# A change to a kernel

A Trainium2 kernel in Tile. Each change is traced through the code before it is run; then its result is given, and at the end why.

## The inputs

From the reference program:

~~~python
kernel_name = 'mk_gps_d1_gnn_r8_e2eb9b'
~~~

The reference program's inputs, by name, type and shape:

~~~text
x: float32 [6250, 256]
src: int32 [106250]
dst: int32 [106250]
edge_attr_64: float32 [106250, 64]
L0_gnn_u: float32 [64, 128]
L0_gnn_W1: float32 [448, 512]
L0_gnn_b1: float32 [512]
L0_gnn_W2: float32 [512, 256]
L0_gnn_b2: float32 [256]
L0_mix_Wq: float32 [4, 256, 256]
L0_mix_Wk: float32 [4, 256, 256]
L0_mix_Wv: float32 [4, 256, 256]
L0_mix_Wo: float32 [4, 256, 256]
L0_mix_bo: float32 [4, 256]
L0_mix_ln1_g: float32 [4, 256]
L0_mix_ln1_b: float32 [4, 256]
L0_mix_W1: float32 [4, 256, 1024]
L0_mix_b1: float32 [4, 1024]
L0_mix_W2: float32 [4, 1024, 256]
L0_mix_b2: float32 [4, 256]
L0_mix_ln2_g: float32 [4, 256]
L0_mix_ln2_b: float32 [4, 256]
L0_ffn_router_w: float32 [32, 256]
L0_ffn_router_b: float32 [32]
L0_ffn_W1: float32 [32, 256, 64]
L0_ffn_b1: float32 [32, 64]
L0_ffn_W2: float32 [32, 64, 256]
L0_ffn_b2: float32 [32, 256]
~~~

## The kernel

This version passes the check below. Parts that the changes do not touch are left out, as marked.

~~~python
from contextlib import ExitStack
import numpy as np
import concourse.bass as bass
import concourse.tile as tile
from concourse import mybir
from concourse._compat import with_exitstack
from concourse.masks import make_identity
F32 = mybir.dt.float32
I32 = mybir.dt.int32
I16 = mybir.dt.int16
BF16 = mybir.dt.bfloat16
U32 = mybir.dt.uint32
AF = mybir.ActivationFunctionType
ALU = mybir.AluOpType
AX = mybir.AxisListType
PSUM = bass.MemoryType.PSUM
DRAM = bass.MemoryType.DRAM
P = 128
N = 6250
D = 256
E = 106250
DE = 64
NT = (N + P - 1) // P
NG = (N + 511) // 512
HEADS, DH = 8, 32
DEPTH = 4
FF = 1024
NHB = FF // P
GH = 512
NX = 32
XH = 64
EPS = 1e-5
QK_SCALE = DH ** -0.25
ET = (E + P - 1) // P
EB = 4
NEB = (ET + EB - 1) // EB
CB = 1
NTAB = 4
TROWS = 6400
TDUMP = NT * P
SOME = 12
MOST = N // P - 1
XCAP = 50 * P
XCLEAR = 8 * P
NBIG = N // (XCLEAR + 1)
XROW = D + 3
XW = 2 * XH + D + 1
C_G1, C_B1, C_G2, C_B2 = 0, 8, 16, 24
C_F1 = 32
C_GB = 64
C_U = 68
NCOL = 69
@with_exitstack
def graph_layer_kernel(ctx, tc, x, src, srct, edge, cols, rows, rwt, gw1, gw2, wq, wk, wv, wo, w1, w2, xw, out):
    nc = tc.nc
    ctx.enter_context(tc.manual_schedule())
    dram = ctx.enter_context(tc.tile_pool(name="dram", bufs=1, space=DRAM))
    const = ctx.enter_context(tc.tile_pool(name="const", bufs=1))
    psum = ctx.enter_context(tc.tile_pool(name="psum", bufs=6, space=PSUM))
    def bank(dtype=F32):
        return psum.tile([P, 512], dtype, name="mm")
    def bank2():
        return psum.tile([P, 2, 512], F32, name="seg", bufs=2)
    ident = const.tile([P, P], F32, name="ident")
    make_identity(nc, ident)
    eps = const.tile([P, 1], F32, name="eps")
    nc.vector.memset(eps, EPS)
    col = const.tile([P, NCOL], F32, name="col")
    lanes = const.tile([P, P], F32, name="lanes")
    nc.gpsimd.iota(lanes, pattern=[[1, P]], base=0, channel_multiplier=0, allow_small_or_imprecise_dtypes=True)
    first = const.tile([P, NX], F32, name="first")
    nc.gpsimd.iota(first, pattern=[[XCAP, NX]], base=0, channel_multiplier=0, allow_small_or_imprecise_dtypes=True)
    free = const.tile([P, NX], F32, name="free")
    spare = const.tile([1, 1], F32, name="spare")
    idle = const.tile([P, P], BF16, name="idle")
    nc.vector.memset(idle, 0.0)
    tabs = [dram.tile([TROWS, DE + 1], F32, name=f"tab{i}") for i in range(NTAB)]
    near = dram.tile([P, ET], I16, name="near")
    xtab = dram.tile([NX * XCAP, XROW], F32, name="xtab")
    def keep_warm(times):
        ps = bank()
        for _ in range(times):
            nc.tensor.matmul(ps, idle, idle[:, :1].to_broadcast([P, 512]), start=True, stop=True)
    keep_warm(28)
    def group(g):
        i0 = 4 * g
        n = min(4, NT - i0)
        r = min(P, N - i0 * P)
        return i0, n, r, i0 * P, min(512, N - i0 * P)
    def pairs(n):
        return [(j, min(2, n - j)) for j in range(0, n, 2)]
    def row_bcast(pool, i0, n, name):
        t = pool.tile([P, n], F32, name=name)
        nc.sync.dma_start(out=t, in_=rows[:, i0:i0 + n].to_broadcast([P, n]))
# ... lines 95 to 97 left out
    def layernorm(small, n, r, source, dest, keep=None):
        st = small.tile([P, 4, 6], F32, name="st")
# ... lines 100 to 102 left out
        for j in range(n):
            nc.vector.bn_stats(out=st[:r, j, :], in_=source(j))
            nc.vector.bn_aggr(out=mv[:r, j, :], in_=st[:r, j, :])
# ... lines 106 to 110 left out
        for j in range(n):
            nc.vector.tensor_scalar(out=dest(j), in0=source(j), scalar1=mv[:r, j, 0:1], scalar2=rs[:r, j:j + 1],
                                    op0=ALU.subtract, op1=ALU.mult)
# ... lines 114 to 125 left out
    qT = qp.tile([P, 2, N], F32, name="qT")
    M = qp.tile([P, 2, D], F32, name="M")
    with ExitStack() as body:
        small = body.enter_context(tc.tile_pool(name="small", bufs=3))
        state = body.enter_context(tc.tile_pool(name="state", bufs=1))
        wff = body.enter_context(tc.tile_pool(name="wff", bufs=1))
        ffp = body.enter_context(tc.tile_pool(name="ffp", bufs=1))
        X = state.tile([P, NT, D], F32, name="X")
# ... lines 134 to 147 left out
        def attn_out(l, g):
            i0, n, r, t0, cnt = group(g)
            for j0, m in pairs(n):
# ... lines 151 to 155 left out
                xs = X[:r, i0 + j0:i0 + j0 + m, :]
                nc.vector.tensor_tensor(out=xs, in0=ps[:r, :m, :], in1=xs, op=ALU.add)
                nc.vector.tensor_tensor(out=xs, in0=xs, in1=BO[l][:r].unsqueeze(1).to_broadcast([r, m, D]), op=ALU.add)
        def attn_out_first(l):
            i0, n, r, t0, cnt = group(0)
            xs = [X[:r, i0 + j0:i0 + j0 + m, :] for j0, m in pairs(n)]
            for x2 in xs:
                nc.vector.tensor_tensor(out=x2, in0=x2, in1=BO[l][:r].unsqueeze(1).to_broadcast([r, 2, D]), op=ALU.add)
            st = small.tile([P, 4, 6], F32, name="st")
# ... lines 165 to 167 left out
            for (j0, m), x2 in zip(pairs(n), xs):
# ... lines 169 to 174 left out
                for j in range(j0, j0 + m):
                    nc.vector.bn_stats(out=st[:r, j, :], in_=X[:r, i0 + j, :])
                    nc.vector.bn_aggr(out=mv[:r, j, :], in_=st[:r, j, :])
# ... lines 178 to 180 left out
            for j in range(n):
                nc.vector.tensor_scalar(out=Z2[0][j][:r], in0=X[:r, i0 + j, :], scalar1=mv[:r, j, 0:1], scalar2=rs[:r, j:j + 1],
                                        op0=ALU.subtract, op1=ALU.mult)
        def norm2(g):
            i0, n, r, t0, cnt = group(g)
            z = [ffp.tile([P, D], F32, name="z2", bufs=4) for _ in range(n)]
            layernorm(small, n, r, lambda j: X[:r, i0 + j, :], lambda j: z[j][:r])
            Z2[g] = z
        def attn_out_t(l, g):
            i0, n, r, t0, cnt = group(g)
# ... lines 191 to 193 left out
        def ff_in(l, g, middle=None):
            i0, n, r, t0, cnt = group(g)
# ... lines 196 to 198 left out
            for b0 in range(0, NHB, m):
# ... lines 200 to 202 left out
                part = [ps[:, i * P:i * P + cnt] if m > 1 else ps[:, :cnt] for i in range(m)]
                for i in range(m):
                    b = b0 + i
                    for k in range(2):
                        nc.tensor.matmul(part[i], w[:, k, b * P:(b + 1) * P], h[:, k, :cnt], start=(k == 0), stop=(k == 1))
                for i in range(m):
                    hid = ffp.tile([P, 512], F32, name="hid", bufs=NHB)
                    c = C_F1 + l * NHB + b0 + i
                    nc.scalar.activation(hid[:, :cnt], part[i], AF.Gelu, bias=col[:, c:c + 1], scale=1.0)
                    HID[g].append(hid)
        def ff_bias(l, g):
            i0, n, r, t0, cnt = group(g)
            xs = X[:r, i0:i0 + n, :]
            nc.vector.tensor_tensor(out=xs, in0=xs, in1=B2[l][:r].unsqueeze(1).to_broadcast([r, n, D]), op=ALU.add)
        def ff_out(l, g, bias=True, then=None):
            i0, n, r, t0, cnt = group(g)
            hid, w = HID.pop(g), FFW["w2", l]
            for j0, m in pairs(n):
# ... lines 221 to 225 left out
                xs = X[:r, i0 + j0:i0 + j0 + m, :]
                nc.vector.tensor_tensor(out=xs, in0=ps[:r, :m, :], in1=xs, op=ALU.add)
                if bias:
                    nc.vector.tensor_tensor(out=xs, in0=xs, in1=B2[l][:r].unsqueeze(1).to_broadcast([r, m, D]), op=ALU.add)
                if then is not None:
                    then(j0, m)
        with ExitStack() as mix:
            wqp = mix.enter_context(tc.tile_pool(name="wqp", bufs=1))
            ap = mix.enter_context(tc.tile_pool(name="ap", bufs=1))
            ep = mix.enter_context(tc.tile_pool(name="ep", bufs=2))
            WQ = {}
            def load_x(g):
                i0, n, r, t0, cnt = group(g)
                nc.sync.dma_start(out=X[:r, i0:i0 + n, :], in_=node_rows(x, i0, n, r))
# ... lines 240 to 250 left out
            def norms_a(g):
                i0, n, r, t0, cnt = group(g)
                st = small.tile([P, 4, 6], F32, name="st")
                mv = small.tile([P, 4, 2], F32, name="mv")
                sd = small.tile([P, 4], F32, name="sd")
                for j in range(n):
                    nc.vector.bn_stats(out=st[:r, j, :], in_=X[:r, i0 + j, :])
                    nc.vector.bn_aggr(out=mv[:r, j, :], in_=st[:r, j, :])
                nc.scalar.activation(sd[:r, :n], mv[:r, :n, 1], AF.Sqrt, bias=eps[:r], scale=1.0)
                LN[g] = mv, sd
            def norms_b(g):
                i0, n, r, t0, cnt = group(g)
# ... lines 263 to 266 left out
                nc.vector.tensor_tensor(out=v1[:r, :n], in0=mv[:r, :n, 1], in1=rs[:r, :n], op=ALU.mult)
                nc.vector.tensor_tensor(out=v1[:r, :n], in0=v1[:r, :n], in1=rs[:r, :n], op=ALU.mult)
                nc.scalar.activation(v1[:r, :n], v1[:r, :n], AF.Sqrt, bias=eps[:r], scale=1.0)
                for j in range(n):
                    nc.vector.tensor_scalar(out=X[:r, i0 + j, :], in0=X[:r, i0 + j, :], scalar1=mv[:r, j, 0:1],
                                            scalar2=rs[:r, j:j + 1], op0=ALU.subtract, op1=ALU.mult)
# ... lines 273 to 275 left out
                for j in range(n):
                    nc.scalar.activation(z[:r, j, :], X[:r, i0 + j, :], AF.Copy, scale=rs1[:r, j:j + 1])
# ... lines 278 to 281 left out
            nc.scalar.activation(wgt, expo, AF.Exp, scale=float(np.log(3.0)))
            norms_a(0)
            norms_b(0)
            srcf = ep.tile([P, ET], F32, name="srcf", bufs=1)
            nc.sync.dma_start(out=srcf.bitcast(I32), in_=src)
            for g in range(3, NG):
                load_x(g)
            nc.vector.tensor_copy(srcf, srcf.bitcast(I32))
            wide = qT[:, 1, N - ET:].bitcast(I32)
            half = qT[:, 1, N - 2 * ET:N - ET].bitcast(I16)[:, :ET]
            nc.sync.dma_start(out=wide, in_=srct.rearrange("o (p t) -> (o p) t", p=P))
            near_row = near.rearrange("(o p) t -> o (p t)", o=1)
            dumpi = ep.tile([P, 1], I32, name="dumpi", bufs=1)
# ... lines 295 to 297 left out
            nc.vector.tensor_scalar(out=twice, in0=wgt, scalar1=2.0, scalar2=None, op0=ALU.mult)
            ebuf = [ep.tile([P, CB * EB, DE + 2], F32, name=f"edge{i}", bufs=1) for i in range(4)]
            for t in ebuf:
                nc.vector.memset(t[:, :, DE:DE + 1], 1.0)
                nc.vector.tensor_copy(t[:, :, DE + 1:], wgt.unsqueeze(1).to_broadcast([P, CB * EB, 1]))
# ... lines 303 to 310 left out
            def clear(e):
                nc.sync.dma_start(out=xtab[e * XCAP:e * XCAP + XCLEAR, :].rearrange("(p r) c -> p r c", p=P),
                                  in_=zero[:, :XROW].unsqueeze(1).to_broadcast([P, XCLEAR // P, XROW]))
            EDGE, ALL, EQ, SUM, PART = {}, {}, {}, {}, {}
            steps = {"load": 0, "match": 0, "split": 0, "sum": 0, "add": 0}
            def edge_load():
# ... lines 317 to 324 left out
                nc.sync.dma_start(out=al[:, :m].rearrange("p m e -> p (m e)"),
                                  in_=near_row[:, t0 * P:(t0 + m) * P].to_broadcast([P, m * P]))
# ... lines 327 to 330 left out
            def edge_match():
# ... lines 332 to 338 left out
                nc.vector.tensor_tensor(out=eq[:, :m], in0=ALL.pop(b)[:, :m],
                                        in1=srcf[:, t0:t0 + m].unsqueeze(2).to_broadcast([P, m, P]), op=ALU.is_equal)
# ... lines 341 to 343 left out
            def edge_split():
# ... lines 345 to 350 left out
                rest = ep.tile([P, EB, DE], F32, name="rest", bufs=3)
                nc.vector.tensor_tensor(out=rest[:, :m], in0=e[:, :m, :DE], in1=upper(e[:, :m, :DE]), op=ALU.subtract)
                low = ep.tile([P, EB, DE], BF16, name="low", bufs=3)
                nc.vector.tensor_tensor(out=low[:, :m], in0=rest[:, :m], in1=upper(rest[:, :m]), op=ALU.subtract)
                PART[b] = upper(rest), low
# ... lines 356 to 371 left out
            def edge_add():
# ... lines 373 to 379 left out
                nc.vector.tensor_scalar(out=a[:, :m], in0=s[:, :m, DE + 1], scalar1=twice, scalar2=dump, op0=ALU.is_ge, op1=ALU.mult)
                row = ep.tile([P, EB], I32, name="row", bufs=4)
                nc.vector.tensor_tensor(out=row[:, :m], in0=srcf[:, t0:t0 + m], in1=a[:, :m], op=ALU.max)
                for i in range(m):
                    nc.gpsimd.indirect_dma_start(
                        out=tabs[i], out_offset=bass.IndirectOffsetOnAxis(ap=row[:, i:i + 1], axis=0),
                        in_=s[:, i, :DE + 1], in_offset=None, compute_op=ALU.add)
# ... lines 387 to 393 left out
            def edges(times=1):
                for _ in range(times):
                    edges_sum()
                    edges_match()
            HT1, EK, QS, KT = {}, {}, {}, {}
            ctxt = {}
            def norm1(g):
                i0, n, r, t0, cnt = group(g)
                z = ap.tile([P, 4, D], F32, name="z1", bufs=3)
                layernorm(small, n, r, lambda j: X[:r, i0 + j, :], lambda j: z[:r, j, :])
                Z1[g] = z
            def norm1_part(g, j0, m):
                i0, n, r, t0, cnt = group(g)
                if j0 == 0:
                    Z1[g] = ap.tile([P, 4, D], F32, name="z1", bufs=3)
                layernorm(small, m, r, lambda j: X[:r, i0 + j0 + j, :], lambda j: Z1[g][:r, j0 + j, :])
            def norm1_t(l, g):
                i0, n, r, t0, cnt = group(g)
                HT1[g] = ap.tile([P, 2, 512], F32, name="hT1") if g + 1 < NG else ffp.tile([P, 2, 512], F32, name="hT2")
                transposed(HT1[g], [Z1[g][:, j, :] for j in range(n)], n, r, cnt, C_G1 + 2 * l, C_B1 + 2 * l)
            def keys(l, g, then=None):
                i0, n, r, t0, cnt = group(g)
# ... lines 416 to 418 left out
                for b in range(2):
# ... lines 420 to 423 left out
                    nc.vector.tensor_reduce(out=gm[:, b:b + 1], in_=ps[:, :cnt], axis=AX.X, op=ALU.max)
# ... lines 425 to 436 left out
                nc.vector.tensor_scalar(out=nb, in0=mx, scalar1=-QK_SCALE, scalar2=None, op0=ALU.mult)
# ... lines 438 to 446 left out
                if g:
                    nc.vector.tensor_tensor(out=ctxt["l"], in0=ctxt["l"], in1=alpha, op=ALU.mult)
# ... lines 449 to 453 left out
            def queries(l, g, which):
                i0, n, r, t0, cnt = group(g)
# ... lines 456 to 463 left out
                if g + 1 < NG:
# ... lines 465 to 469 left out
                nc.vector.tensor_reduce(out=qm[:r, :mh], in_=qp, axis=AX.X, op=ALU.max)
                nc.vector.tensor_tensor(out=q[:r, :mh], in0=qp, in1=qm[:r, :mh].unsqueeze(2).to_broadcast([r, mh, DH]),
# ... lines 472 to 474 left out
            def queries_norm(g, which):
                q, mh = QS[g, which]
                r = group(g)[2]
                sm = small.tile([P, 2 * HEADS], F32, name="sm")
                nc.vector.tensor_reduce(out=sm[:r, :mh], in_=q[:r, :mh], axis=AX.X, op=ALU.add)
                nc.vector.reciprocal(sm[:r, :mh], sm[:r, :mh])
                nc.vector.tensor_tensor(out=q[:r, :mh], in0=q[:r, :mh],
                                        in1=sm[:r, :mh].unsqueeze(2).to_broadcast([r, mh, DH]), op=ALU.mult)
# ... lines 483 to 486 left out
            def keys_t(g):
                i0, n, r, t0, cnt = group(g)
# ... lines 489 to 498 left out
            def queries_t(g, blocks=(0, 1), between=None):
                i0, n, r, t0, cnt = group(g)
# ... lines 501 to 512 left out
            def context(g, blocks=(0, 1)):
                i0, n, r, t0, cnt = group(g)
# ... lines 515 to 523 left out
                else:
                    for b in blocks:
                        nc.vector.scalar_tensor_tensor(out=ctxt["C"][:, b], in0=ctxt["C"][:, b], scalar=alpha[:, b:b + 1],
                                                       in1=ps[:, b], op0=ALU.mult, op1=ALU.add)
# ... lines 528 to 531 left out
            def context_last(l, fill):
                g = NG - 1
                i0, n, r, t0, cnt = group(g)
# ... lines 535 to 538 left out
                for b in range(2):
                    nc.vector.tensor_scalar(out=C[:, b], in0=C[:, b], scalar1=alpha[:, b:b + 1], scalar2=rl[:, b:b + 1],
                                            op0=ALU.mult, op1=ALU.mult)
                ps = [bank()[:, :D] for _ in range(2)]
                for b in range(2):
                    nc.tensor.matmul(ps[b], kt[b][:r, :P], Z1[g][:r, 0, :], start=True, stop=True)
                    nc.vector.scalar_tensor_tensor(out=C[:, b], in0=ps[b], scalar=rl[:, b:b + 1], in1=C[:, b],
                                                   op0=ALU.mult, op1=ALU.add)
                GT = ap.tile([P, 512], F32, name="kt", bufs=2).rearrange("p (k c) -> p k c", k=2)
                gc, bc = C_G1 + 2 * l, C_B1 + 2 * l
                for b in range(2):
                    pt = [bank()[:, :P] for _ in range(2)]
                    for k in range(2):
                        nc.tensor.transpose(pt[k], C[:, b, k * P:(k + 1) * P], ident)
                    nc.scalar.activation(GT[:, 0, b * P:(b + 1) * P], pt[0], AF.Identity, bias=col[:, bc:bc + 1],
                                         scale=col[:, gc:gc + 1])
                    nc.vector.tensor_scalar(out=GT[:, 1, b * P:(b + 1) * P], in0=pt[1], scalar1=col[:, gc + 1:gc + 2],
                                            scalar2=col[:, bc + 1:bc + 2], op0=ALU.mult, op1=ALU.add)
                    if b == 0:
                        fill[0]()
                CT = ap.tile([P, 512], F32, name="ek", bufs=2)[:, :2 * P].rearrange("p (b c) -> p b c", b=2)
                for b in range(2):
                    pv = bank()[:, :P]
                    for k in range(2):
                        nc.tensor.matmul(pv, WQ[l][:, k, 2 * D + b * P:2 * D + (b + 1) * P], GT[:, k, b * P:(b + 1) * P],
                                         start=(k == 0), stop=(k == 1))
                    nc.vector.tensor_tensor(out=CT[:, b], in0=pv, in1=heads, op=ALU.mult)
                for b in range(2):
                    ps = bank()
                    nc.tensor.matmul(ps[:, :D], CT[:, b], FFW["wo", l][:, b, :], start=True, stop=True)
                    nc.scalar.copy(M[:, b], ps[:, :D])
                fill[1]()
            norm1_t(0, 0)
            norms_a(1)
            clear_tabs()
            load_wo(0)
            load_bo(0)
            load_w1(0)
            load_w2(0)
            for g in range(NG - 1):
                if g:
                    keys_t(g - 1)
# ... lines 581 to 587 stand in the diff
                        queries_t(g - 1)
                    queries(0, g, 0)
                    queries(0, g, 1)
                keys(0, g, then=rest)
                for i in range(2):
                    queries_norm(g, i)
                if g:
                    context(g - 1)
                if g == 1:
                    nc.vector.tensor_copy(half, wide)
# ... lines 598 to 611 stand in the diff
                g = NG - 2
                queries_t(g, (0,), between=lambda: keys_t(g + 1))
                context_last(l, (lambda: (queries_norm(g + 1, 0), queries_t(g, (1,))), lambda: queries_t(g + 1)))
            keys(0, NG - 1, then=lambda: queries(0, NG - 1, 0))
            context(NG - 2)
            last_steps(0)
            for l in range(DEPTH - 1):
                attn_out_first(l)
                load_wqkv(l + 1)
                attn_out(l, 1)
                attn_out_t(l, 0)
                edges()
                norm2(1)
                load_wo(l + 1)
                for g in range(NG - 1):
                    def middle():
                        if g == 1:
                            norm2(2)
                        edges()
                        ff_bias(l, g)
                    ff_in(l, g, middle=middle)
                    edges()
                    attn_out_t(l, g + 1)
                    if g:
                        context_t(g - 1)
                    if 0 < g < NG - 2:
                        attn_out(l, g + 2)
                        norm2(g + 2)
                    elif g:
                        load_bo(l + 1)
                    def then(j0, m):
                        norm1_part(g, j0, m)
                        if j0 == 0:
                            edges()
                    ff_out(l, g, bias=False, then=then)
                    if l * (NG - 1) + g < NX:
                        clear(l * (NG - 1) + g)
                    if g:
                        edges_match()
                        context(g - 1)
                    else:
                        attn_out(l, 2)
                        edges_match()
                    norm1_t(l + 1, g)
                    edges_sum()
                    if g + 2 < NG:
# ... lines 658 to 664 stand in the diff
                load_w1(n)
                ff_bias(l, g + 1)
                keys_t(g)
                queries(n, g, 0)
                queries(n, g, 1)
                queries_norm(g, 0)
                ff_out(l, g + 1, bias=False)
                load_w2(n)
                norm1(g + 1)
                queries_norm(g, 1)
                context(g, (0,))
                norm1_t(n, g + 1)
                context(g, (1,))
                keys(n, g + 1, then=lambda: queries(n, g + 1, 0))
                if n + 1 == DEPTH:
                    while steps["add"] < NEB:
                        edges()
                last_steps(n)
            l = DEPTH - 1
        with ExitStack() as gs:
            gw = gs.enter_context(tc.tile_pool(name="gw", bufs=1, reuse_waits="tile"))
            gp = gs.enter_context(tc.tile_pool(name="gp", bufs=1, reuse_waits="tile"))
            gwx = gw.tile([P, 2, GH], F32, name="gwx")
            gwe = gw.tile([P, GH], F32, name="gwe")
            gwu = gw.tile([P, GH], F32, name="gwu")
            gwo = gw.tile([P, GH // P, D], F32, name="gwo")
            gb2 = row_bcast(gw, 2 * DEPTH * D, D, "gb2")
            rb = row_bcast(gw, (2 * DEPTH + 1) * D, NX, "rb")
            rw = gw.tile([P, 2, NX], F32, name="rw")
# ... lines 694 to 700 left out
            before = gw.tile([P, P], BF16, name="before")
            nc.gpsimd.memset(before, 1.0)
            nc.gpsimd.affine_select(out=before, in_=before, compare_op=ALU.is_gt, fill=0.0, base=0,
# ... lines 704 to 706 left out
            nc.vector.tensor_copy(free, first)
            down = gw.tile([P, NX], F32, name="down")
            nc.vector.tensor_scalar(out=down, in0=lanes[:, :NX], scalar1=-1.0, scalar2=float(NX), op0=ALU.mult, op1=ALU.add)
            number = gw.tile([P, NT], I32, name="number")
            nc.gpsimd.iota(number, pattern=[[P, NT]], base=0, channel_multiplier=1)
            XT, ZX, AGG, GT, GHID, ROWS, OH = {}, {}, {}, {}, {}, {}, {}
            def graph_load(g):
                i0, n, r, t0, cnt = group(g)
# ... lines 715 to 726 left out
            def graph_in(g):
                i0, n, r, t0, cnt = group(g)
                xt, tb = XT[g]
                zx = [gp.tile([P, D], F32, name="zx", bufs=4) for _ in range(n)]
                layernorm(small, n, r, lambda j: xt[:r, j, :], lambda j: zx[j][:r])
                nc.vector.tensor_tensor(out=tb[:r, :n, 0:2], in0=tb[:r, :n, 0:2], in1=tb[:r, :n, 2:4], op=ALU.add)
                nc.vector.tensor_tensor(out=tb[:r, :n, 0], in0=tb[:r, :n, 0], in1=tb[:r, :n, 1], op=ALU.add)
                rc = small.tile([P, 4], F32, name="rc")
                nc.vector.tensor_scalar(out=rc[:r, :n], in0=tb[:r, :n, 0, DE], scalar1=1.0, scalar2=None, op0=ALU.max)
                nc.vector.reciprocal(rc[:r, :n], rc[:r, :n])
                ag = tb.rearrange("p j i c -> p j (i c)")
                for h in (1, 0):
                    nc.vector.tensor_tensor(out=ag[:r, :n, h * DE:(h + 1) * DE], in0=ag[:r, :n, :DE],
                                            in1=rc[:r, :n].unsqueeze(2).to_broadcast([r, n, DE]), op=ALU.mult)
                ZX[g], AGG[g] = zx, ag
            def graph_hidden_t(g):
                i0, n, r, t0, cnt = group(g)
                xT = gp.tile([P, 2, 512], F32, name="xT")
                transposed(xT, ZX.pop(g), n, r, cnt)
                ag = AGG.pop(g)
                ps = bank()
                for j in range(n):
                    nc.tensor.transpose(ps[:, j * P:j * P + r], ag[:r, j, :2 * DE], ident[:r, :r])
                aT = gp.tile([P, 512], F32, name="aT")
                nc.vector.tensor_copy(aT[:, :cnt], ps[:, :cnt])
                GT[g] = xT, aT
            def graph_hidden(g):
                i0, n, r, t0, cnt = group(g)
# ... lines 755 to 771 left out
            def graph_rest(g):
                i0, n, r, t0, cnt = group(g)
                xt, _ = XT.pop(g)
                xs = X[:r, i0:i0 + n, :]
                nc.vector.tensor_tensor(out=xs, in0=xs, in1=gb2[:r].unsqueeze(1).to_broadcast([r, n, D]), op=ALU.add)
                nc.vector.tensor_tensor(out=xs, in0=xs, in1=xt[:r, :n, :], op=ALU.add)
            def graph_rows(g, j0, m, ps):
                i0, n, r, t0, cnt = group(g)
                if j0 == 0:
                    rows = gp.tile([P, n, XROW], F32, name="rows" if n > 1 else "rows1")
                    ROWS[g] = rows, gp.tile([P, 4, D], F32, name="z3")
                    nc.vector.tensor_copy(rows[:r, :n, D].bitcast(I32), number[:r, i0:i0 + n])
                rows, z = ROWS[g]
                nc.vector.tensor_tensor(out=rows[:r, j0:j0 + m, :D], in0=ps[:r, :m, :], in1=X[:r, i0 + j0:i0 + j0 + m, :],
                                        op=ALU.add)
                layernorm(small, m, r, lambda j: rows[:r, j0 + j, :D], lambda j: z[:r, j0 + j, :],
                          keep=rows[:, j0:j0 + m, D + 1:])
            def graph_out(g, which=(0, 1)):
                i0, n, r, t0, cnt = group(g)
# ... lines 791 to 798 left out
            def per_expert(r, n, a):
                return a[:r].unsqueeze(1).to_broadcast([r, n, NX])
            def choose_t(g):
                i0, n, r, t0, cnt = group(g)
                rows, z = ROWS[g]
                GT["z", g] = zT = gp.tile([P, 2, 512], F32, name="zT")
                transposed(zT, [z[:, j, :] for j in range(n)], n, r, cnt)
            def choose(g):
                i0, n, r, t0, cnt = group(g)
# ... lines 808 to 812 left out
                def per_node(a):
                    return a[:r, :n].unsqueeze(2).to_broadcast([r, n, NX])
# ... lines 815 to 817 left out
                nc.vector.tensor_reduce(out=best[:r, :n], in_=lg[:r, :n], axis=AX.X, op=ALU.max)
                nc.vector.tensor_tensor(out=lg[:r, :n], in0=lg[:r, :n], in1=per_node(best), op=ALU.is_equal)
                nc.vector.tensor_tensor(out=lg[:r, :n], in0=lg[:r, :n], in1=per_expert(r, n, down), op=ALU.mult)
                nc.vector.tensor_reduce(out=best[:r, :n], in_=lg[:r, :n], axis=AX.X, op=ALU.max)
                oh = gp.tile([P, 4, NX], BF16, name="oh")
                nc.vector.tensor_tensor(out=oh[:r, :n], in0=per_expert(r, n, down), in1=per_node(best), op=ALU.is_equal)
                OH[g] = oh, lg, best
            def route(g):
                i0, n, r, t0, cnt = group(g)
                rows, z = ROWS.pop(g)
# ... lines 828 to 831 left out
                for j in range(n - 1):
                    nc.tensor.matmul(ps[:r, j + 1:], ones[:r, :r], oh[:r, j:j + 1].to_broadcast([r, n - 1 - j, NX]),
# ... lines 834 to 836 left out
                nc.vector.tensor_tensor(out=lg[:r, :n], in0=ps[:r], in1=per_expert(r, n, free), op=ALU.add)
                nc.vector.tensor_tensor(out=free, in0=tot, in1=free, op=ALU.add)
                nc.vector.tensor_tensor(out=lg[:r, :n], in0=lg[:r, :n], in1=oh[:r, :n], op=ALU.mult)
                nc.vector.tensor_reduce(out=best[:r, :n], in_=lg[:r, :n], axis=AX.X, op=ALU.add)
                to = small.tile([P, 4], I32, name="to")
                nc.vector.tensor_copy(to[:r, :n], best[:r, :n])
                for j in range(n):
                    st = nc.gpsimd.indirect_dma_start(
                        out=xtab, out_offset=bass.IndirectOffsetOnAxis(ap=to[:r, j:j + 1], axis=0),
                        in_=rows[:r, j, :], in_offset=None)
                    tc.declare_no_dep(st.ins, group="xtab", reason="rows of other nodes")
                    tc.add_to_no_dep_group("xtab", st.ins)
                    nc.gpsimd.memset(spare, 0.0)
# ... lines 850 to 857 left out
            graph_in(0)
            for g in range(NG - 1):
                ff_in(l, g)
                if g:
                    graph_in(g)
                attn_out_t(l, g + 1)
                if g:
                    graph_out(g - 1)
                graph_hidden_t(g)
                graph_load(g + 1)
                ff_out(l, g)
                graph_rest(g)
                if g:
                    choose_t(g - 1)
                else:
                    graph_bias()
                if g + 2 < NG:
                    attn_out(l, g + 2)
                    norm2(g + 2)
                if g:
                    choose(g - 1)
                if g + 3 == NG:
                    attn.close()
                    tw = ctx.enter_context(tc.tile_pool(name="tw", bufs=1, side="right", reuse_waits="tile"))
                    for e in range(NX // 2):
                        expert_weights(e)
                    hbuf = [tw.tile([P, 2 * P], F32, name=f"xh{i}") for i in range(2)]
                    for t in hbuf:
                        nc.gpsimd.memset(t[XH:, :], 0.0)
                        nc.gpsimd.memset(t[XH:XH + 1, :], 1.0)
                    mine2 = tw.tile([P, 4], F32, name="mine2")
                    nc.gpsimd.iota(mine2[:, :2], pattern=[[1, 2]], base=0, channel_multiplier=2, allow_small_or_imprecise_dtypes=True)
                    nc.gpsimd.iota(mine2[:, 2:3], pattern=[[0, 1]], base=0, channel_multiplier=1, allow_small_or_imprecise_dtypes=True)
                    tok = tw.tile([P, 2 * NX + MOST], I32, name="tok")
                    nc.gpsimd.iota(tok, pattern=[[0, 2 * NX + MOST]], base=N, channel_multiplier=0)
# ... lines 893 to 907 stand in the diff
            graph_rest(g)
            ps = bank().rearrange("p (j d) -> p j d", j=2)
            for b, h in enumerate(HID.pop(g)):
                nc.tensor.matmul(ps[:r, 0, :], h[:, :r], FFW["w2", l][:, b, :], start=(b == 0), stop=False)
            choose_t(g - 1)
            choose(g - 1)
            for b, h in enumerate(GHID[g]):
                nc.tensor.matmul(ps[:r, 0, :], h[:, :r], gwo[:, b, :], start=False, stop=(b == GH // P - 1))
            route(g - 1)
            graph_rows(g, 0, 1, ps)
            keep_warm(9)
            choose_t(g)
            keep_warm(1)
            choose(g)
            keep_warm(6)
            route(g)
            keep_warm(24)
    mp = ctx.enter_context(tc.tile_pool(name="mp", bufs=1, reuse_waits="tile"))
    ld = ctx.enter_context(tc.tile_pool(name="ld", bufs=3, reuse_waits="tile"))
    count = mp.tile([P, NX], F32, name="count")
    nc.vector.tensor_tensor(out=count, in0=free, in1=first, op=ALU.subtract)
    used = mp.tile([P, NX, 2], I32, name="used")
    for t in range(2):
        nc.vector.tensor_scalar(out=used[:, :, t], in0=count, scalar1=mine2[:, t:t + 1], scalar2=None, op0=ALU.is_gt)
# ... lines 932 to 947 stand in the diff
    nc.vector.tensor_scalar(out=sel, in0=ends, scalar1=mine, scalar2=None, op0=ALU.is_le)
    nc.vector.tensor_reduce(out=which, in_=sel, axis=AX.X, op=ALU.add)
    nc.vector.tensor_scalar(out=which, in0=which, scalar1=float(NX - 1), scalar2=None, op0=ALU.min)
    nc.vector.tensor_scalar(out=sel, in0=lanes[:, :NX], scalar1=which, scalar2=None, op0=ALU.is_equal)
    skip = mp.tile([P, NX], F32, name="skip")
    nc.vector.tensor_tensor(out=skip, in0=ends, in1=more, op=ALU.subtract)
    at = mp.tile([P, 4], F32, name="at")
    nc.vector.tensor_tensor(out=skip, in0=skip, in1=sel, op=ALU.mult)
    nc.vector.tensor_reduce(out=at[:, 0:1], in_=skip, axis=AX.X, op=ALU.add)
    nc.vector.tensor_tensor(out=at[:, 0:1], in0=mine, in1=at[:, 0:1], op=ALU.subtract)
    nc.vector.tensor_scalar(out=at[:, 0:1], in0=at[:, 0:1], scalar1=2.0, scalar2=float(P), op0=ALU.add, op1=ALU.mult)
    nc.vector.tensor_tensor(out=sel, in0=sel, in1=count, op=ALU.mult)
    nc.vector.tensor_reduce(out=at[:, 2:3], in_=sel, axis=AX.X, op=ALU.add)
    nc.vector.tensor_tensor(out=at[:, 2:3], in0=at[:, 2:3], in1=at[:, 0:1], op=ALU.subtract)
    nc.vector.scalar_tensor_tensor(out=at[:, 1:2], in0=at[:, 2:3], scalar=0.0, in1=at[:, 0:1], op0=ALU.is_gt, op1=ALU.mult)
    of = mp.tile([P, 3], I32, name="of")
    nc.vector.tensor_copy(of[:, 0:1], which)
    nc.vector.scalar_tensor_tensor(out=of[:, 1:2], in0=which, scalar=float(XCAP), in1=at[:, 1:2], op0=ALU.mult, op1=ALU.add)
    nc.vector.tensor_copy(of[:, 2:3], ends[:, NX - 1:])
    used2 = mp.tile([P, MOST], I32, name="used2")
    ps = bank()
# ... lines 969 to 1006 stand in the diff
        nc.sync.dma_start(out=XW2[s], in_=xw[bass.ds(e, 1), :, :].rearrange("o p c -> (o p) c"))
    def other_load(s):
        t = ld.tile([P, XROW], F32, name="xg", bufs=SOME)
        a = nc.values_load(of[s:s + 1, 1:2], engines=[nc.sync.engine], min_val=0, max_val=NX * XCAP - P, skip_runtime_bounds_check_because="the table holds no other")
        nc.sync.dma_start(out=t, in_=xtab[bass.ds(a, P), :])
        XG["more", s] = t.unsqueeze(1)
    def parts(s):
        if isinstance(s, tuple):
            i = s[1]
            return 1, XW2[i], used2[:, i:i + 1], tok[:, 2 * NX + i:2 * NX + i + 1]
        return 2, XWT[s], used[:, s], tok[:, 2 * s:2 * s + 2]
    def expert_z(s):
        n, w, mask, to = parts(s)
        xg = XG[s]
        Z[s] = z = ld.tile([P, 2, D], F32, name="z")
        for t in range(n):
            nc.vector.tensor_scalar(out=z[:, t], in0=xg[:, t, :D], scalar1=xg[:, t, D + 1:D + 2], scalar2=xg[:, t, D + 2:D + 3],
                                    op0=ALU.subtract, op1=ALU.mult)
        nc.vector.copy_predicated(out=to, mask=mask, data=xg[:, :, D].bitcast(I32))
    def expert_t(s):
        n = parts(s)[0]
        z = Z.pop(s)
        ps = bank().rearrange("p (k c) -> p k c", k=2)
        for t in range(n):
            zv = z[:, t].rearrange("p (c k) -> p c k", k=2)
            for k in range(2):
                nc.tensor.transpose(ps[:, k, t * P:(t + 1) * P], zv[:, :, k], ident)
        ZT[s] = zT = ld.tile([P, 2, 2 * P], F32, name="zT")
        nc.scalar.copy(zT[:, :, :n * P], ps[:, :, :n * P])
    def expert_hidden(s, turn):
        n, w, mask, to = parts(s)
        zT = ZT.pop(s)
        ps = bank()
        for k in range(2):
            nc.tensor.matmul(ps[:XH, :n * P], w[:, k * XH:(k + 1) * XH], zT[:, k, :n * P], start=(k == 0), stop=(k == 1))
        h = hbuf[turn % 2]
        nc.scalar.activation(h[:XH, :n * P], ps[:XH, :n * P], AF.Relu, bias=w[:XH, XW - 1:], scale=1.0)
        HX[s] = h
    def expert_out(s):
        n, w, mask, to = parts(s)
        xg = XG.pop(s)
        h = HX.pop(s)
        ps = bank().rearrange("p (t d) -> p t d", t=2)
        for t in range(n):
            nc.tensor.matmul(ps[:, t], h[:, t * P:(t + 1) * P], w[:, 2 * XH:2 * XH + D], start=True, stop=True)
        o = ld.tile([P, 2, D], F32, name="o", bufs=8)
        nc.vector.scalar_tensor_tensor(out=o[:, :n], in0=ps[:, :n], scalar=0.0, in1=xg[:, :, :D], op0=ALU.max, op1=ALU.add)
        for t in range(n):
            st = nc.gpsimd.indirect_dma_start(out=out, out_offset=bass.IndirectOffsetOnAxis(ap=to[:, t:t + 1], axis=0),
# ... lines 1056 to 1061 stand in the diff
        expert_z(slots[0])
        for s in range(m + 2):
            if s + 1 < m:
                expert_z(slots[s + 1])
            if s < m:
                expert_t(slots[s])
            if 1 <= s < m + 1:
                expert_hidden(slots[s - 1], s - 1)
            if s >= 2:
                expert_out(slots[s - 2])
            if between is not None:
                between(s)
    def loads(s):
        if s == 0:
# ... lines 1076 to 1082 stand in the diff
    left = nc.values_load(of[0:1, 2:3], min_val=0, max_val=MOST)
    with tc.If(left > SOME):
        def ahead(s):
            i = SOME + 6 + s
            if i < MOST:
                other_weights(i)
                other_load(i)
        for i in range(SOME, SOME + 6):
            other_weights(i)
            other_load(i)
        experts([("more", i) for i in range(SOME, MOST)], ahead)
def _laid_out(i):
    src = np.concatenate([i["src"], np.full(P * ET - E, N, i["src"].dtype)]).reshape(P, ET)
    edge = i["edge_attr_64"]
    edge = np.concatenate([edge, np.zeros((P * ET - E, DE), edge.dtype)]).reshape(P, ET, DE)
    def cols(a):
        return np.asarray(a).reshape(-1, P).T
    col = np.concatenate([cols(i[f"L0_mix_{n}"]) for n in ("ln1_g", "ln1_b", "ln2_g", "ln2_b", "b1")]
                         + [cols(i["L0_gnn_b1"]), cols(i["L0_gnn_u"][0])], axis=1)
    row = np.concatenate([np.asarray(i[n]).reshape(-1)
                          for n in ("L0_mix_bo", "L0_mix_b2", "L0_gnn_b2", "L0_ffn_router_b")])[None]
    b1 = np.asarray(i["L0_ffn_b1"])
    xw2 = np.concatenate([i["L0_ffn_W2"], i["L0_ffn_b2"][:, None, :]], axis=1)
    xw2 = np.concatenate([xw2, np.concatenate([b1, np.zeros((NX, 1), b1.dtype)], axis=1)[:, :, None]], axis=2)
    xw2 = np.concatenate([xw2, np.zeros((NX, P - XH - 1, D + 1), b1.dtype)], axis=1)
    xw = np.concatenate([np.asarray(i["L0_ffn_W1"]).reshape(NX, P, 2 * XH), xw2], axis=2)
    return {
        "x": i["x"], "src": src, "srct": src.T.reshape(1, -1), "edge": edge, "cols": col, "rows": row, "rwt": np.asarray(i["L0_ffn_router_w"]).T,
        "gw1": i["L0_gnn_W1"], "gw2": i["L0_gnn_W2"], "wq": i["L0_mix_Wq"], "wk": i["L0_mix_Wk"], "wv": i["L0_mix_Wv"],
        "wo": i["L0_mix_Wo"], "w1": i["L0_mix_W1"], "w2": i["L0_mix_W2"], "xw": xw,
    }
def kernel(**inputs):
# ... lines 1115 to 1122 left out
    args.append(nc.dram_tensor("out_x", (N, D), F32, kind="ExternalOutput").ap())
# ... lines 1124 to 1127 left out
~~~

## The check

Each version is built for the chip and then run in the instruction-level simulator with its race detector on. The run must end, and the outputs must be finite and agree with the reference within bounds. A version can fail by a data race, a semaphore race, a deadlock, NaN or inf, wrong values, a read of memory that it has not written, or a refusal by the build. The simulator fills memory that was never written with NaN and refuses most reads of bytes that still belong to an earlier tile. Tile gives a tile its slot at its first write; tiles of one tag take their slots in the order in which the code first writes them, while other ready work may be reordered; a deadlock over slots is found when the kernel is built.

## Change 1, to the kernel above

~~~diff
--- before.py
+++ after.py
@@ -581,7 +581,7 @@
                 else:
                     keep_warm(6)
                 norms_b(g + 1)
-                if g + 2 < NG:
+                if g and g + 2 < NG:
                     norms_a(g + 2)
                 def rest():
                     if g:
@@ -598,14 +598,15 @@
                     nc.sync.dma_start(out=near, in_=half)
                     edge_load()
                     edge_load()
-                elif g == 3:
+                elif g == 5:
                     edge_match()
                     edge_split()
                     edge_load()
+                elif g == 7:
                     edge_match()
                     edge_split()
-                elif g > 3:
-                    edges()
+                if g == 0:
+                    norms_a(2)
                 norm1_t(0, g + 1)
             keys_t(NG - 2)
             def last_steps(l):
@@ -658,7 +659,7 @@
                         qk(l + 1, g)
                     else:
                         keys(l + 1, g)
-                    edges(2 - g % 2)
+                    edges(1 if g % 4 == 3 else 2)
                 g = NG - 2
                 n = l + 1
                 ff_in(l, g + 1)
@@ -893,15 +894,16 @@
                 elif g + 2 == NG:
                     for e in range(NX // 2, NX):
                         expert_weights(e)
+                if g + 2 == NG:
+                    graph_in(g + 1)
                 graph_hidden(g)
                 if g:
                     route(g - 1)
             g = NG - 1
             r = group(g)[2]
             ff_in(l, g)
-            graph_in(g)
+            graph_hidden_t(g)
             graph_out(g - 1, (0,))
-            graph_hidden_t(g)
             graph_hidden(g)
             graph_out(g - 1, (1,))
             ff_bias(l, g)
@@ -932,16 +934,50 @@
     XG, Z, ZT, HX = {}, {}, {}, {}
     for e in range(NX):
         XG[e] = mp.tile([P, 2, XROW], F32, name=f"xg{e}")
-        nc.sync.dma_start(out=XG[e], in_=xtab[e * XCAP:e * XCAP + 2 * P, :].rearrange("(p t) c -> p t c", t=2))
+        st = nc.sync.dma_start(out=XG[e], in_=xtab[e * XCAP:e * XCAP + 2 * P, :].rearrange("(p t) c -> p t c", t=2))
+        tc.add_to_no_dep_group("xg", st.ins)
+    one_row = mp.tile([P, NX], F32, name="one_row")
+    nc.vector.memset(one_row, 1.0)
     mine = mine2[:, 2:3]
+    big = mp.tile([P, NX], F32, name="big")
+    nth = mp.tile([P, NX], F32, name="nth")
+    nc.vector.tensor_scalar(out=big, in0=count, scalar1=float(XCLEAR), scalar2=None, op0=ALU.is_gt)
+    nc.vector.tensor_tensor_scan(out=nth, data0=one_row, data1=big, initial=0.0, op0=ALU.mult, op1=ALU.add)
+    each = mp.tile([P, NBIG, NX], F32, name="each")
+    part = mp.tile([P, NBIG, NX], F32, name="part")
+    full = [P, NBIG, NX]
+    nc.vector.tensor_tensor(out=each, in0=nth.unsqueeze(1).to_broadcast(full),
+                            in1=lanes[:, 1:NBIG + 1].unsqueeze(2).to_broadcast(full), op=ALU.is_equal)
+    nc.vector.tensor_tensor(out=each, in0=each, in1=big.unsqueeze(1).to_broadcast(full), op=ALU.mult)
+    own = mp.tile([P, NBIG], F32, name="own")
+    row = mp.tile([P, NBIG], F32, name="row")
+    nc.vector.tensor_tensor(out=part, in0=each, in1=count.unsqueeze(1).to_broadcast(full), op=ALU.mult)
+    nc.vector.tensor_reduce(out=own, in_=part, axis=AX.X, op=ALU.add)
+    nc.vector.tensor_tensor(out=part, in0=each, in1=free.unsqueeze(1).to_broadcast(full), op=ALU.mult)
+    nc.vector.tensor_reduce(out=row, in_=part, axis=AX.X, op=ALU.add)
+    rest = mp.tile([P, NBIG], I32, name="rest")
+    nc.vector.tensor_scalar(out=rest, in0=own, scalar1=-1.0, scalar2=None, op0=ALU.mult)
+    nc.vector.tensor_scalar(out=rest, in0=rest, scalar1=P - 1, scalar2=None, op0=ALU.bitwise_and)
+    nc.vector.tensor_scalar(out=own, in0=rest, scalar1=mine, scalar2=float(1 << 21), op0=ALU.is_le, op1=ALU.mult)
+    nc.vector.tensor_tensor(out=row, in0=row, in1=own, op=ALU.add)
+    blank = mp.tile([P, XROW], F32, name="blank")
+    nc.gpsimd.memset(blank, 0.0)
+    rows_i = mp.tile([P, NBIG], I32, name="rows_i")
+    nc.vector.tensor_scalar(out=rows_i, in0=row, scalar1=mine, scalar2=None, op0=ALU.add)
+    for k in range(NBIG):
+        st = nc.gpsimd.indirect_dma_start(out=xtab, out_offset=bass.IndirectOffsetOnAxis(ap=rows_i[:, k:k + 1], axis=0),
+                                          in_=blank, in_offset=None, bounds_check=NX * XCAP - 1, oob_is_err=False)
+        tc.declare_no_dep(st.ins, group="blank", reason="rows of other experts")
+        tc.declare_no_dep(st.ins, group="xg", reason="rows of each expert's first two tiles")
+        tc.declare_no_dep(st.ins, group="xtab", reason="rows of nodes")
+        tc.add_to_no_dep_group("blank", st.ins)
+        nc.gpsimd.memset(spare, 0.0)
     more_i = mp.tile([P, NX], I32, name="more_i")
     nc.vector.tensor_scalar(out=more_i, in0=count, scalar1=float(P - 1), scalar2=None, op0=ALU.add)
     nc.vector.tensor_scalar(out=more_i, in0=more_i, scalar1=7, scalar2=None, op0=ALU.arith_shift_right)
     more = mp.tile([P, NX], F32, name="more")
     nc.vector.tensor_scalar(out=more, in0=more_i, scalar1=-2.0, scalar2=0.0, op0=ALU.add, op1=ALU.max)
     ends = mp.tile([P, NX], F32, name="ends")
-    one_row = mp.tile([P, NX], F32, name="one_row")
-    nc.vector.memset(one_row, 1.0)
     nc.vector.tensor_tensor_scan(out=ends, data0=one_row, data1=more, initial=0.0, op0=ALU.mult, op1=ALU.add)
     which = mp.tile([P, 1], F32, name="which")
     sel = mp.tile([P, NX], F32, name="sel")
@@ -969,38 +1005,6 @@
     nc.tensor.transpose(ps[:, :MOST], at[:MOST, 2:3].to_broadcast([MOST, P]), ident[:MOST, :MOST])
     nc.vector.tensor_scalar(out=used2, in0=ps[:, :MOST], scalar1=mine, scalar2=None, op0=ALU.is_gt)
     keep_warm(20)
-    big = mp.tile([P, NX], F32, name="big")
-    nth = mp.tile([P, NX], F32, name="nth")
-    nc.vector.tensor_scalar(out=big, in0=count, scalar1=float(XCLEAR), scalar2=None, op0=ALU.is_gt)
-    nc.vector.tensor_tensor_scan(out=nth, data0=one_row, data1=big, initial=0.0, op0=ALU.mult, op1=ALU.add)
-    each = mp.tile([P, NBIG, NX], F32, name="each")
-    part = mp.tile([P, NBIG, NX], F32, name="part")
-    full = [P, NBIG, NX]
-    nc.vector.tensor_tensor(out=each, in0=nth.unsqueeze(1).to_broadcast(full),
-                            in1=lanes[:, 1:NBIG + 1].unsqueeze(2).to_broadcast(full), op=ALU.is_equal)
-    nc.vector.tensor_tensor(out=each, in0=each, in1=big.unsqueeze(1).to_broadcast(full), op=ALU.mult)
-    own = mp.tile([P, NBIG], F32, name="own")
-    row = mp.tile([P, NBIG], F32, name="row")
-    nc.vector.tensor_tensor(out=part, in0=each, in1=count.unsqueeze(1).to_broadcast(full), op=ALU.mult)
-    nc.vector.tensor_reduce(out=own, in_=part, axis=AX.X, op=ALU.add)
-    nc.vector.tensor_tensor(out=part, in0=each, in1=free.unsqueeze(1).to_broadcast(full), op=ALU.mult)
-    nc.vector.tensor_reduce(out=row, in_=part, axis=AX.X, op=ALU.add)
-    rest = mp.tile([P, NBIG], I32, name="rest")
-    nc.vector.tensor_scalar(out=rest, in0=own, scalar1=-1.0, scalar2=None, op0=ALU.mult)
-    nc.vector.tensor_scalar(out=rest, in0=rest, scalar1=P - 1, scalar2=None, op0=ALU.bitwise_and)
-    nc.vector.tensor_scalar(out=own, in0=rest, scalar1=mine, scalar2=float(1 << 21), op0=ALU.is_le, op1=ALU.mult)
-    nc.vector.tensor_tensor(out=row, in0=row, in1=own, op=ALU.add)
-    blank = mp.tile([P, XROW], F32, name="blank")
-    nc.gpsimd.memset(blank, 0.0)
-    rows_i = mp.tile([P, NBIG], I32, name="rows_i")
-    nc.vector.tensor_scalar(out=rows_i, in0=row, scalar1=mine, scalar2=None, op0=ALU.add)
-    def blank_rows():
-        for k in range(NBIG):
-            st = nc.gpsimd.indirect_dma_start(out=xtab, out_offset=bass.IndirectOffsetOnAxis(ap=rows_i[:, k:k + 1], axis=0),
-                                              in_=blank, in_offset=None, bounds_check=NX * XCAP - 1, oob_is_err=False)
-            tc.declare_no_dep(st.ins, group="blank", reason="rows of other experts")
-            tc.add_to_no_dep_group("blank", st.ins)
-            nc.gpsimd.memset(spare, 0.0)
     def other_weights(s):
         XW2[s] = ld.tile([P, XW], F32, name="w", bufs=SOME)
         e = nc.values_load(of[s:s + 1, 0:1], engines=[nc.sync.engine], min_val=0, max_val=NX - 1, skip_runtime_bounds_check_because="the table holds no other")
@@ -1056,6 +1060,7 @@
                                               in_=o[:, t], in_offset=None, bounds_check=N - 1, oob_is_err=False)
             tc.declare_no_dep(st.ins, group="out", reason="rows of other nodes")
             tc.add_to_no_dep_group("out", st.ins)
+            nc.gpsimd.memset(spare, 0.0)
     XW2 = {}
     def experts(slots, between=None):
         m = len(slots)
@@ -1076,7 +1081,6 @@
             for i in range(SOME):
                 other_weights(i)
         elif s == 12:
-            blank_rows()
             for i in range(SOME):
                 other_load(i)
     experts(list(range(NX)) + [("more", i) for i in range(SOME)], loads)
~~~

### Trace

1. The diff, in order.
   - First loop: `norms_a(2)` leaves its place at g=0 and reappears just before `norm1_t(0, 1)` (tags st, mv, sd of `small`).
   - Edge work: match/split/load goes to g==5, match/split to g==7, and the `edges()` for g>3 go.
   - Depth loop: `edges(2 - g % 2)` becomes `edges(1 if g % 4 == 3 else 2)`.
   - Graph tail: `graph_in(NG-1)` moves into trip g=NG-2; `graph_hidden_t` moves ahead of `graph_out(g - 1, (0,))`.
   - Expert head: the XG loads join group "xg". The `big … rows_i` block and the blanking scatters move up, with no-dep declarations against "xg" and "xtab". `one_row` moves up.
   - `expert_out` gains `nc.gpsimd.memset(spare, 0.0)`; `blank_rows()` leaves `loads`.

2. Does `norms_b(2)` still find its statistics? NG = 6761//512 = 13, so g runs 0..11. Before the loop: `norms_a(0)`, `norms_b(0)`, `norms_a(1)`. Trip 0 runs `norms_b(1)`, later `norms_a(2)`. Trip 1 runs `norms_b(2)` then `norms_a(3)`. Trip 10 runs `norms_a(12)`, and trip 11 runs `norms_b(12)` with no further `norms_a`. The three `small` slots hold fewer live statistics at g=0 than before.

3. Is the edge pipeline's sequence intact? Old: load, load (g=1), match, split, load, match, split (g=3), then 8 `edges()` at g=4..11. New: load, load (g=1), match, split, load (g=5), match, split (g=7). When the prologue ends, the state is what the old code had just after g==3, so `ALL.pop(b)` sees the same order and the `ebuf` rotation is unchanged in order.

4. Does the source of the neighbour list survive the delay? `wide` and `half` lie in qT columns from 6250 − 2·831 = 4588, reused by late query groups. They are copied to DRAM at g==1 by `nc.sync.dma_start(out=near, in_=half)`, and the loads read `near`, not qT. Delaying matches therefore touches no qT bytes.

5. Are all blocks still added? ET = 831, NEB = 208. If the depth-loop call runs for g=0..11, the old sum is 18 per layer and the new is 9·2 + 3·1 = 21, three more per layer, nine in all against the eight removed. Per layer there is one `edges()` first, then four single steps per g. New total is 3·(1+48+21) = 210, old 8 + 3·67 = 209. Both exceed 208, as do the old matches at 2+209, so the step functions must already tolerate calls past the end (their guards are left out). The closing line is `while steps["add"] < NEB: edges()`, which finishes any remainder before `last_steps(n)` in the final layer, so graph loads come after every add.

6. Does `graph_in(12)` in trip g=11 find its inputs? In that trip `graph_load(g + 1)` precedes it, so XT[12] exists. `graph_hidden_t(11)` has already popped ZX[11] and AGG[11]; the four `zx` slots have had their transposes issued, and group 12 needs one tile (n=1, r=106). `graph_rest(11)` popped XT[11]; XT[12] stays until `graph_rest(12)`. OH[10] is live across this point, from `choose(10)` to `route(10)`; `graph_in` takes zx, rc and layernorm tiles, and no printed tag collides. No slot waits on a later instruction.

7. `graph_hidden_t(12)` before `graph_out(11, (0,))`: it writes `xT` and `aT`, last read by `graph_hidden(11)` in the previous trip. It does not write GHID, which `graph_out(11)` reads. `graph_hidden(12)` still falls between the two `graph_out` halves as before. Its own inputs, ZX[12] and AGG[12], come from step 6. The key GT[12] is set before `graph_hidden(12)`.

8. Names in the moved block: `count`, `free`, `lanes`, `mine` and `one_row` are all written before use; `one_row` is memset before both scans. Tile shapes and count in `mp` are unchanged. Operands are the same DVE instructions as before. `blank` is memset on GpSimd before the scatters that source it, and that dependency is not waived.

9. Is blanking without order against the XG loads safe? XG e reads rows e·6400 to e·6400+255. Blanking acts only where `big` is set, count > 1024. Its start is `free` = first + count, at least 1025 rows in. Lanes with `rest <= mine` get 1<<21 added, beyond `bounds_check` (204799) and dropped. For an absent k, each is zero, so own=0, rest=0, and all 128 lanes go out of bounds. With count 1100: 1152−1100 = 52, lanes 0..51 write rows 1100..1151. Disjoint from the loads.

10. And against node scatters ("xtab")? Nodes occupy rows below `free`; the blank rows start at `free`. They are disjoint too, and row length 1036 bytes is above the 512 B under which the Trainium skill's DMA page says a read-modify-write occurs. The cleared range is rows 0..1023, also apart.

11. Does `other_load` lose an order? It reads `xtab` on sync after the blanks in program order, and no declaration excuses it from them. Could the waiver blank→scatter break the chain scatter→blank→other_load? The XG loads carry no waiver against the scatters and sit earlier on sync; sync waits for the scatters before issuing those, so a later sync load is behind that wait. Completion is awaited through semaphores, not queue order, so the DMA page's warning about two DMAs on one queue is met.

12. The new `memset(spare, 0.0)` after each output scatter writes only `spare`, which nobody reads; its GpSimd neighbours are descriptor issues that do not touch it. Removing `blank_rows()` at s==12 removes no wait others relied on: its writes precede `other_load` by more than before.

13. Weighing: no fault found. The riskiest new access is the blanking scatter left unordered with XG loads and node scatters; the lines `big … is_gt` XCLEAR and the `1 << 21` offset with `bounds_check` keep the rows disjoint. The remaining doubt is how the detector treats indirect writes, and the existing unordered scatters already rest on the same kind of declaration with disjoint rows. The forecast is a pass.

Verdict before the run: it passes the check (chance of passing: 83 in 100).

### Result

The version passed the check. It also gave the right result on a Trainium2 chip.

## Why change 1 passed

A near version produced NaN or inf:

~~~text
NonfiniteError: xtab_86 has 19943 nan elements, 60.15625%
~~~

From that version to this one:

~~~diff
--- before.py
+++ after.py
@@ -42,5 +42,6 @@
 MOST = N // P - 1
 XCAP = 50 * P
-XCLEAR = 2 * P
+XCLEAR = 8 * P
+NBIG = N // (XCLEAR + 1)
 XROW = D + 3
 XW = 2 * XH + D + 1
@@ -934,8 +935,42 @@
     for e in range(NX):
         XG[e] = mp.tile([P, 2, XROW], F32, name=f"xg{e}")
-        nc.sync.dma_start(out=XG[e], in_=xtab[e * XCAP:e * XCAP + 2 * P, :].rearrange("(p t) c -> p t c", t=2))
+        st = nc.sync.dma_start(out=XG[e], in_=xtab[e * XCAP:e * XCAP + 2 * P, :].rearrange("(p t) c -> p t c", t=2))
+        tc.add_to_no_dep_group("xg", st.ins)
     one_row = mp.tile([P, NX], F32, name="one_row")
     nc.vector.memset(one_row, 1.0)
     mine = mine2[:, 2:3]
+    big = mp.tile([P, NX], F32, name="big")
+    nth = mp.tile([P, NX], F32, name="nth")
+    nc.vector.tensor_scalar(out=big, in0=count, scalar1=float(XCLEAR), scalar2=None, op0=ALU.is_gt)
+    nc.vector.tensor_tensor_scan(out=nth, data0=one_row, data1=big, initial=0.0, op0=ALU.mult, op1=ALU.add)
+    each = mp.tile([P, NBIG, NX], F32, name="each")
+    part = mp.tile([P, NBIG, NX], F32, name="part")
+    full = [P, NBIG, NX]
+    nc.vector.tensor_tensor(out=each, in0=nth.unsqueeze(1).to_broadcast(full),
+                            in1=lanes[:, 1:NBIG + 1].unsqueeze(2).to_broadcast(full), op=ALU.is_equal)
+    nc.vector.tensor_tensor(out=each, in0=each, in1=big.unsqueeze(1).to_broadcast(full), op=ALU.mult)
+    own = mp.tile([P, NBIG], F32, name="own")
+    row = mp.tile([P, NBIG], F32, name="row")
+    nc.vector.tensor_tensor(out=part, in0=each, in1=count.unsqueeze(1).to_broadcast(full), op=ALU.mult)
+    nc.vector.tensor_reduce(out=own, in_=part, axis=AX.X, op=ALU.add)
+    nc.vector.tensor_tensor(out=part, in0=each, in1=free.unsqueeze(1).to_broadcast(full), op=ALU.mult)
+    nc.vector.tensor_reduce(out=row, in_=part, axis=AX.X, op=ALU.add)
+    rest = mp.tile([P, NBIG], I32, name="rest")
+    nc.vector.tensor_scalar(out=rest, in0=own, scalar1=-1.0, scalar2=None, op0=ALU.mult)
+    nc.vector.tensor_scalar(out=rest, in0=rest, scalar1=P - 1, scalar2=None, op0=ALU.bitwise_and)
+    nc.vector.tensor_scalar(out=own, in0=rest, scalar1=mine, scalar2=float(1 << 21), op0=ALU.is_le, op1=ALU.mult)
+    nc.vector.tensor_tensor(out=row, in0=row, in1=own, op=ALU.add)
+    blank = mp.tile([P, XROW], F32, name="blank")
+    nc.gpsimd.memset(blank, 0.0)
+    rows_i = mp.tile([P, NBIG], I32, name="rows_i")
+    nc.vector.tensor_scalar(out=rows_i, in0=row, scalar1=mine, scalar2=None, op0=ALU.add)
+    for k in range(NBIG):
+        st = nc.gpsimd.indirect_dma_start(out=xtab, out_offset=bass.IndirectOffsetOnAxis(ap=rows_i[:, k:k + 1], axis=0),
+                                          in_=blank, in_offset=None, bounds_check=NX * XCAP - 1, oob_is_err=False)
+        tc.declare_no_dep(st.ins, group="blank", reason="rows of other experts")
+        tc.declare_no_dep(st.ins, group="xg", reason="rows of each expert's first two tiles")
+        tc.declare_no_dep(st.ins, group="xtab", reason="rows of nodes")
+        tc.add_to_no_dep_group("blank", st.ins)
+        nc.gpsimd.memset(spare, 0.0)
     more_i = mp.tile([P, NX], I32, name="more_i")
     nc.vector.tensor_scalar(out=more_i, in0=count, scalar1=float(P - 1), scalar2=None, op0=ALU.add)
@@ -970,6 +1005,4 @@
     nc.tensor.transpose(ps[:, :MOST], at[:MOST, 2:3].to_broadcast([MOST, P]), ident[:MOST, :MOST])
     nc.vector.tensor_scalar(out=used2, in0=ps[:, :MOST], scalar1=mine, scalar2=None, op0=ALU.is_gt)
-    bits = mp.tile([P, MOST], I32, name="bits")
-    nc.vector.tensor_scalar(out=bits, in0=used2, scalar1=-1.0, scalar2=None, op0=ALU.mult)
     keep_warm(20)
     def other_weights(s):
@@ -991,8 +1024,4 @@
         xg = XG[s]
         Z[s] = z = ld.tile([P, 2, D], F32, name="z")
-        if isinstance(s, tuple):
-            i = s[1]
-            nc.vector.tensor_tensor(out=xg.bitcast(I32), in0=xg.bitcast(I32), in1=bits[:, i:i + 1].unsqueeze(2).to_broadcast([P, 1, XROW]),
-                                    op=ALU.bitwise_and)
         for t in range(n):
             nc.vector.tensor_scalar(out=z[:, t], in0=xg[:, t, :D], scalar1=xg[:, t, D + 1:D + 2], scalar2=xg[:, t, D + 2:D + 3],
~~~

The weak place is a partly filled tile read by `other_load`, which fetches 128 whole rows of `xtab`. The near version's message gives 19943 NaN elements, 60.15625%: 19943 = 77 × 259, and 77/128 is that share. So one 128-row read met 77 rows that nothing had written and 51 node rows; it is `other_load`'s, since each XG load reads 256 rows, all of them cleared. That version cleared only `2 * P` rows per expert and zeroed the tail with `bitwise_and` after the load, which is too late, because the check already stops at the load's own read of the NaN in `xtab`.

Here `XCLEAR = 8 * P` covers every tail of an expert with at most 1024 rows. Above that, `big` picks the expert and the scatter writes `blank` from row `free` up to the next multiple of 128. `NBIG` = 6250 // 1025 = 6 is enough, since seven such experts would exceed N. Unused slots get offset 0 by `is_gt`, `mult`, so they read an expert's first tile, which is cleared.

The change moves this block ahead and waives order only against "xg", "xtab" and "blank". `other_load` is in none of them, so it stays ordered behind the blanks. The waived pairs are disjoint: the XG loads read rows 0 to 255 and the nodes lie below `free`. The rule, that memory never written is filled with NaN, comes from the checker's description and the message.

The trace in hindsight. The forecast was right. Steps 9 to 11 decided it: blank rows start at `free`, at least 1025 rows in, beyond the XG loads and the nodes, and `other_load` keeps its order behind them. Recounted, 210 and 209 edge steps against 208, 4588, 52 blank lanes for 1100 and the bound 204799 all hold. 

The trace treated the blanks as a race only. It never asked what fills a tail for a count of 1024 or less, or where an unused slot reads; an unfilled tail is the near version's fault. Step 5 rests on left-out guards in the step functions, step 6 partly on left-out tags. The pass shows that in this run the detector reported nothing about the indirect writes doubted in step 13.

To carry over. When a block that initialises the tail of a DRAM table is moved and its order waived, check that its rows are disjoint from each waived group and that every later whole-tile read still waits for it. Masking after the load does not help, because the load itself reads the unwritten rows.
